# A change to a kernel

A Trainium2 kernel in raw Bass. Each change is traced through the code before it is run; then its result is given, and at the end why.

## The inputs

The reference program's inputs, by name, type and shape:

~~~text
x: float32 [2, 1024, 256]
ctx_1024: float32 [2, 154, 256]
g_xattn: float32 [4]
g_ffn: float32 [4]
L0_xattn_Wq: float32 [256, 256]
L0_xattn_Wk: float32 [256, 256]
L0_xattn_Wv: float32 [256, 256]
L0_xattn_gru_wih: float32 [768, 256]
L0_xattn_gru_whh: float32 [768, 256]
L0_xattn_gru_bih: float32 [768]
L0_xattn_gru_bhh: float32 [768]
L0_xattn_slot_norm_w: float32 [256]
L0_xattn_input_norm_w: float32 [256]
L0_ffn_packed_weight: int32 [16384]
L0_ffn_weight_scale: float32 [1]
L0_ffn_bias: float32 [256]
L1_xattn_wq: float32 [256, 256]
L1_xattn_bq: float32 [256]
L1_xattn_wk: float32 [256, 256]
L1_xattn_bk: float32 [256]
L1_xattn_wv: float32 [256, 256]
L1_xattn_bv: float32 [256]
L1_xattn_wo: float32 [256, 256]
L1_xattn_bo: float32 [256]
L1_ffn_weight: float32 [256, 256]
L1_ffn_aux_weight1: float32 [256, 256]
L1_ffn_aux_weight2: float32 [256, 256]
L1_ffn_bias: float32 [256]
L2_xattn_Wq: float32 [256, 256]
L2_xattn_bq: float32 [256]
L2_xattn_Wk: float32 [256, 256]
L2_xattn_bk: float32 [256]
L2_xattn_Wv: float32 [256, 256]
L2_xattn_bv: float32 [256]
L2_xattn_Wo: float32 [256, 256]
L2_xattn_bo: float32 [256]
L2_ffn_Wr: float32 [8, 256]
L2_ffn_br: float32 [8]
L2_ffn_W1: float32 [8, 1024, 256]
L2_ffn_b1: float32 [8, 1024]
L2_ffn_W2: float32 [8, 256, 1024]
L2_ffn_b2: float32 [8, 256]
L3_xattn_Wq: float32 [256, 256]
L3_xattn_bq: float32 [256]
L3_xattn_Wk: float32 [256, 256]
L3_xattn_bk: float32 [256]
L3_xattn_Wv: float32 [256, 256]
L3_xattn_bv: float32 [256]
L3_ffn_router_w: float32 [32, 256]
L3_ffn_router_bias: float32 [32]
L3_ffn_gate_w: float32 [32, 128, 256]
L3_ffn_up_w: float32 [32, 128, 256]
L3_ffn_down_w: float32 [32, 256, 128]
L3_ffn_sgate_w: float32 [512, 256]
L3_ffn_sup_w: float32 [512, 256]
L3_ffn_sdown_w: float32 [256, 512]
~~~

## The kernel

This version passes the check below. Parts that the changes do not touch are left out, as marked.

~~~python
from contextlib import ExitStack
import concourse.bass as bass
from concourse import mybir
F32 = mybir.dt.float32
BF16 = mybir.dt.bfloat16
I32 = mybir.dt.int32
U32 = mybir.dt.uint32
ALU = mybir.AluOpType
ACT = mybir.ActivationFunctionType
AX = mybir.AxisListType
P = 128
B, S, D, M = 2, 1024, 256, 154
C = D // P
T = B * S // P
GT = 4
GN = GT * P
G = T // GT
GB = G // B
MR = M - P
BM = B * M
# ... lines 21 to 29 left out
LN_EPS, RMS_EPS = 1e-5, 1e-6
RSQRT_MAGIC = 0x5F3759DF
NEWTON = 3
class Chain:
    def __init__(self, eng, sem, per_turn=0, turn=0):
        self.eng, self.sem, self.n = eng, sem, 0
        self.base, self.per_turn = turn * per_turn, per_turn
    def step(self, ins):
        ins.then_inc(self.sem, 1)
        self.n += 1
    def settle(self, n=None):
        self.eng.wait_ge(self.sem, self.base + (self.n if n is None else n))
# ... lines 42 to 45 left out
        self.sem, self.base, n = sem, {}, 0
# ... lines 47 to 60 left out
def build(nc, d, out, last_stage):
    ctx = ExitStack()
    with ctx:
        def sb(name, shape, dt=F32):
            return ctx.enter_context(nc.sbuf_tensor(name, shape, dt))
        def sem(name):
            return ctx.enter_context(nc.semaphore(name))
# ... lines 68 to 70 left out
        bank = [psum[:, i] for i in range(8)]
        x_tok = sb("x_tok", [P, T, D])
        ident = sb("ident", [P, P])
        ones = sb("ones", [P, P])
        ctxT = sb("ctxT", [P, C, BM])
        tanh_g = sb("tanh_g", [P, 8])
        arena = sb("arena", [P, 32768])
# ... lines 78 to 83 left out
            return arena[:, at:at + cols]
        xn = sb("xn", [P, G, GT, D])
        xq = sb("xq", [P, 2, GT * D], BF16)
        xnT = sb("xnT", [P, 2, C, GN])
        stats = sb("stats", [P, 2, GT, 6])
        meanvar = sb("meanvar", [P, 2, GT, 2])
        add_row = sb("add_row", [P, 5, D])
        ident_bf = sb("ident_bf", [P, P], BF16)
        scrap = sb("scrap", [P, 64])
        scraps = iter(range(64))
        def take_wait(dve):
            k = next(scraps)
            dve.memset(scrap[:, k:k + 1], 0.0)
        nwt = sb("nwt", [P, 2, 3, T])
        hT = carve(C * T * P).rearrange("p (c n) -> p c n", c=C)
        wqkv0 = carve(3 * C * D).rearrange("p (w c n) -> p w c n", w=3, c=C)
        wih = carve(C * 3 * D).rearrange("p (c n) -> p c n", c=C)
        whh = carve(C * 3 * D).rearrange("p (c n) -> p c n", c=C)
        vec0 = carve(16 * C).rearrange("p (v c) -> p v c", c=C)
        sq = carve(2 * C * GN).rearrange("p (q c n) -> p q c n", q=2, c=C)
        PnT = carve(C * BM).rearrange("p (c n) -> p c n", c=C)
        kvT = carve(2 * C * BM).rearrange("p (w c n) -> p w c n", w=2, c=C)
        kqT = carve(C * BM).rearrange("p (c n) -> p c n", c=C)
        vW = carve(B * 3 * D).rearrange("p (b n) -> p b n", b=B)
        vWr = carve(B * 3 * D).rearrange("p (b n) -> p b n", b=B)
# ... lines 109 to 114 stand in the diff
        gate_r = carve(2 * GN).rearrange("p (q n) -> p q n", q=2)
        gate_z = carve(2 * GN).rearrange("p (q n) -> p q n", q=2)
        gate_u = carve(2 * GN).rearrange("p (q n) -> p q n", q=2)
        cand = carve(2 * GN).rearrange("p (q n) -> p q n", q=2)
        small = carve(256)
        rms16 = small[:, 0:T]
        mx = small[:, 16:32].rearrange("p (k b q) -> p k b q", k=2, b=B)[:, :, :, 0:2]
# ... lines 122 to 128 stand in the diff
        unpacked = sb("unpacked", [P, C, D // 4], I32)
        tern = sb("tern", [P, C, D], BF16)
        qT = xnT[:].bitcast(BF16)
        wscale = sb("wscale", [P, 1])
        amax = sb("amax", [P, G, 3, GT])
        used[0] = 0
        wmha = carve(2 * 4 * C * D).rearrange("p (l w c n) -> p l w c n", l=2, w=4, c=C)
        vmha = carve(2 * 4 * C).rearrange("p (l v c) -> p l v c", l=2, v=4)
        qhT = carve(2 * C * GN).rearrange("p (u c n) -> p u c n", u=2, c=C)
        keys = carve(C * B * 2 * M).rearrange("p (c b h m) -> p c b h m", c=C, b=B, h=2)
        ctxR = carve(C * B * P).rearrange("p (c b n) -> p c b n", c=C, b=B)
        vals = carve(B * H * P + P)
        valsR = carve(B * 4 * P + P)
        probs = carve(2 * H * M).rearrange("p (u h m) -> p u h m", u=2, h=H)
        probsR = carve(2 * H * 32).rearrange("p (u h m) -> p u h m", u=2, h=H)
        probsT = carve(2 * 20 * P).rearrange("p (u h m) -> p u h m", u=2, h=20)
        headsT = carve(2 * C * GN).rearrange("p (u c n) -> p u c n", u=2, c=C)
        smax = carve(2 * H).rearrange("p (u h) -> p u h", u=2)
        nmax = carve(2 * H).rearrange("p (u h) -> p u h", u=2)
        hsum = carve(2 * H).rearrange("p (u h) -> p u h", u=2)
        rsum = carve(2 * H).rearrange("p (u h) -> p u h", u=2)
        bvrow = carve(C * P).rearrange("p (c n) -> p c n", c=C)
        mask16 = sb("mask16", [P, 2])
        mask32 = sb("mask32", [P, 4])
# ... lines 153 to 177 left out
        vals6 = carve(B * D).rearrange("p (b n) -> p b n", b=B)
        vals6R = carve(B * D).rearrange("p (b n) -> p b n", b=B)
        sc6 = carve(2 * GT * M).rearrange("p (u t m) -> p u t m", u=2, t=GT)
        probs6T = carve(2 * GN).rearrange("p (u n) -> p u n", u=2)
        probs6R = carve(2 * GN).rearrange("p (u n) -> p u n", u=2)
# ... lines 183 to 195 left out
        hshared = arena[:, 30720:30720 + 2048].rearrange("p (h n) -> p h n", n=GN)
# ... lines 197 to 204 left out
        before = sb("before", [P, P], BF16)
# ... lines 206 to 211 left out
        for s_, E_, K_, NT_, region in ((5, E2, 1, NT2, xq[:].rearrange("p u n -> p (u n)").bitcast(F32)),
# ... lines 213 to 218 left out
            route[s_] = dict(
                E=E_, K=K_, NT=NT_,
# ... lines 221 to 241 left out
        def head_steps():
            for n in range(-1, T + 1):
# ... lines 244 to 257 left out
                yield n, ops
# ... lines 259 to 292 left out
        vals_ready = series("vals_ready", {l: B for l in range(2)})
# ... lines 294 to 328 left out
            sem(k) for k in ("scored6", "scores_read6", "max_ready6", "exp_ready6", "turned6", "main_copied6",
                             "rest_copied6", "pv_done6"))
        consts_made = sem("consts_made")
        gains_ready = sem("gains_ready")
        dve_step = sem("dve_step")
        xn_ready = Alternate(series("xn_ready_even", {s: G for s in (0, 2, 4, 6)}), series("xn_ready_odd", {s: G for s in (1, 3, 5, 7)}))
        turned = series("turned", {s: G * C for s in (0, 1, 3, 5, 6, 7)})
        xnT_ready = series("xnT_ready", {s: G * C for s in (0, 1, 3, 5, 6, 7)})
        h_ready = sem("h_ready")
        c_sq = sem("c_sq")
        c_ms = sem("c_ms")
        c_rms = sem("c_rms")
        c_pn = sem("c_pn")
        c_kv = sem("c_kv")
        c_kv_copied = sem("c_kv_copied")
        c_kq = sem("c_kq")
        c_kq_copied = sem("c_kq_copied")
        c_vw = sem("c_vw")
        c_vw_copied = sem("c_vw_copied")
        sq_ready = sem("sq_ready")
        ms_ready = sem("ms_ready")
        diag_ready = sem("diag_ready")
        spread_ready = sem("spread_ready")
        spread_copied = sem("spread_copied")
# ... lines 353 to 363 stand in the diff
        cand_ready = sem("cand_ready")
        slotsT_ready = sem("slotsT_ready")
        x_done = Alternate(series("x_done_even", {s: G for s in (0, 2, 4, 6)}), series("x_done_odd", {s: G for s in (1, 3, 5, 7)}))
        xs5 = nc.dram_tensor("xs5", (NT2 * P, D), F32, kind="Internal").ap()
        ys5 = nc.dram_tensor("ys5", (NT2 * P, D), F32, kind="Internal").ap()
        xs7 = nc.dram_tensor("xs7", (NT4 * P, D), F32, kind="Internal").ap()
        ys7 = nc.dram_tensor("ys7", (NT4 * P, D), F32, kind="Internal").ap()
        block = ctx.enter_context(nc.Block())
        def route_constants_gpsimd(pool):
            pool.memset(zeros[:], 0.0).then_inc(route_consts, 1)
            pool.memset(ones_bf[:], 1.0).then_inc(route_consts, 1)
            pool.iota(iota_e[:], [[1, 32]], base=0, channel_multiplier=0,
                      allow_small_or_imprecise_dtypes=True).then_inc(route_consts, 1)
            pool.iota(iota_n[:], [[1, 96]], base=0, channel_multiplier=0,
                      allow_small_or_imprecise_dtypes=True).then_inc(route_consts, 1)
            pool.wait_ge(route_consts, 2)
            pool.affine_select(before[:], ones_bf[:], [[1, P]], ALU.is_gt, 0.0, base=0,
                               channel_multiplier=-1).then_inc(route_consts, 1)
            pool.affine_select(upto[:, 0], ones_bf[:, 0:32], [[1, 32]], ALU.is_gt, 0.0, base=0,
                               channel_multiplier=-1).then_inc(route_consts, 1)
            pool.affine_select(upto[:, 1], ones_bf[:, 0:32], [[1, 32]], ALU.is_ge, 0.0, base=0,
                               channel_multiplier=-1).then_inc(route_consts, 1)
        def place(s, g):
            if s == 7 and g == 2:
                return xnT_more
            return xnT_last if s == 7 and g == 3 else xnT[:, g % 2]
        def route_tensor(pe, s, wr, wr_loaded, free):
            r = route[s]
            E = r["E"]
# ... lines 393 to 407 left out
            for n in range(T):
                dst = bank[4][:, n * E:(n + 1) * E]
                ins = pe.matmul(dst, before[:], r["any_hot"][:, n], start=True, stop=(n == 0))
                if n:
                    ins = pe.matmul(dst, ones_bf[:], r["earlier"][:, n], start=False, stop=True)
# ... lines 413 to 428 left out
        def route_vector(dve, ch, s, br):
            r = route[s]
            E, K, NT = r["E"], r["K"], r["NT"]
            dve.wait_ge(route_consts, 7)
            for g in range(G):
# ... lines 434 to 452 left out
                with nc.allow_low_precision(reason="sums of zeros and ones"):
# ... lines 454 to 470 left out
            dve.tensor_scalar(r["tiles_b"][0:E], ones[0:E], r["count"][0:E, 0:1], None, ALU.mult).then_inc(tiles_ready.sem, 1)
# ... lines 472 to 506 left out
        def shares_vector(dve, ch):
# ... lines 508 to 515 left out
            ch.step(dve.reciprocal(total[:, 0:T], total[:, 0:T]))
# ... lines 517 to 584 left out
            def step(q, u, first=False):
                sp.wait_ge(*in_turned.at(7, 2 * (q + 1)))
                load(q + 2, u)
                if not first:
                    sp.wait_ge(*out_ready.at(7, q))
                    store(q - 1, 1 - u)
# ... lines 591 to 631 left out
            def step(q, u, turn, first=False):
                now, ahead = experts_of(q), experts_of(q + 1)
                hidden(q + 1, 1 - u, ahead)
                turn_in(u, turn)
                output(q, u, now, first)
                turn_hidden(q + 1, 1 - u)
# ... lines 638 to 735 left out
            def step(q, u, first=False):
                sp.wait_ge(*in_turned.at(5, q + 1))
                load(q + 2, u)
                if not first:
                    sp.wait_ge(*out_ready.at(5, q))
                    store(q - 1, 1 - u)
# ... lines 742 to 783 left out
            def step(i, u, turn):
                now, ahead = expert_of(i), expert_of(i + 1)
                hidden(i + 1, 1 - u, ahead)
                turn_in(u, turn)
                output(i, u, now)
                turn_hidden(i + 1, 1 - u)
# ... lines 790 to 862 left out
        def combine_parts(dve, ch, g):
            dve.wait_ge(gathered5_in[g], 16 * GT)
            for n in range(g * GT, (g + 1) * GT):
# ... lines 866 to 868 left out
                yield
            yield from next_norm_parts(dve, ch, 5, g)
        def single_context_tensor(pe):
# ... lines 872 to 876 left out
            pe.matmul(bank[1][:, 0:3], ones[0:3], max6[0:3, 4:7], start=True, stop=True).then_inc(max_spread, 1)
# ... lines 878 to 884 left out
            for b in range(B):
# ... lines 886 to 889 left out
            for b in range(B):
                for c in range(C):
                    ins = pe.matmul(bank[0][0:MR, b * D:(b + 1) * D], ctxT[:, c, b * M + P:(b + 1) * M], w6[:, 1, c],
# ... lines 893 to 909 left out
        def single_context_vector(dve, ch):
# ... lines 911 to 914 left out
            for c in range(C):
                ch.step(dve.tensor_scalar(bq6[:, c], ones[:], vec6[:, 0, c:c + 1], None, ALU.mult))
# ... lines 917 to 923 left out
            ch.step(dve.reciprocal(max6[:, 12:15], max6[:, 8:11]))
# ... lines 925 to 933 left out
            dve.tensor_copy(vals6R[0:MR].rearrange("p b n -> p (b n)"), bank[0][0:MR]).then_inc(ctx6_ready, 1)
# ... lines 935 to 939 left out
        def single_tensor(pe):
            def scores(g):
                b = g // GB
# ... lines 943 to 956 left out
            for g in range(G):
                if g + 1 < G:
                    scores(g + 1)
                u, b = g % 2, g // GB
# ... lines 961 to 968 left out
                for t in range(GT):
                    ins = pe.transpose(bank[5][0:MR, t * P:(t + 1) * P], sc6[:, u, t, P:M], ident[:])
# ... lines 971 to 975 left out
                for t in range(GT):
                    dst = bank[6 + t // 2][:, (t % 2) * D:(t % 2 + 1) * D]
                    pe.matmul(dst, probs6T[:, u, t * P:(t + 1) * P], vals6[:, b], start=True, stop=False)
                    ins = pe.matmul(dst, probs6R[0:MR, u, t * P:(t + 1) * P], vals6R[0:MR, b], start=False, stop=True)
# ... lines 980 to 1000 left out
        def single_vector(dve, ch):
            def scores(g):
                u, b = g % 2, g // GB
# ... lines 1004 to 1015 left out
            def finish(g):
                u = g % 2
                dve.wait_ge(exp_ready6, g + 1)
                ch.step(dve.reciprocal(col6[:, u, 3], col6[:, u, 2]))
                yield
                ch.settle()
                ch.step(dve.tensor_scalar(col6[:, u, 3], col6[:, u, 3], gain(6), None, ALU.mult))
                yield
# ... lines 1024 to 1026 left out
                dve.tensor_copy(probs6R[0:MR, u], bank[5][0:MR]).then_inc(rest_copied6, 1)
                yield
                dve.wait_ge(*row_added.at(6, g + 1))
                ch.settle()
                for t in range(GT):
# ... lines 1032 to 1037 left out
                    yield
# ... lines 1039 to 1052 left out
        def rsqrt_newton(ch, v, y, t):
# ... lines 1054 to 1056 left out
            for _ in range(NEWTON):
# ... lines 1058 to 1060 left out
                yield
# ... lines 1062 to 1064 left out
                yield
# ... lines 1066 to 1068 left out
                yield
            ch.settle(k)
        def layer_norm_parts(dve, ch, s, g):
            u = g % 2
            for t in range(GT):
                ch.step(dve.bn_stats(stats[:, u, t], x_tok[:, g * GT + t]))
                k = ch.n
                yield
# ... lines 1077 to 1080 left out
            yield
# ... lines 1082 to 1085 left out
            yield
            ch.settle(k)
            yield from rsqrt_newton(ch, v, y, t_)
            for t in range(GT):
# ... lines 1090 to 1094 left out
                yield
# ... lines 1096 to 1099 left out
        def run(parts, between=()):
            between = iter(between)
            for _ in parts:
# ... lines 1103 to 1112 left out
        def copy_turned(act, s, g, dst):
            for c in range(C):
                act.wait_ge(*turned.at(s, g * C + c + 1))
                act.activation(dst[:, c], bank[c][:], ACT.Copy).then_inc(xnT_ready.sem, 1)
# ... lines 1117 to 1119 left out
        def slot_iterations_gpsimd(pool):
            pool.wait_ge(*xnT_ready.at(0, G * C))
            pool.sem_inc(h_ready, 8)
            def squares(turn, q, first=False):
# ... lines 1124 to 1126 left out
                pool.tensor_tensor(sq[:, q % 2], hT[:, :, q * GN:(q + 1) * GN], hT[:, :, q * GN:(q + 1) * GN],
# ... lines 1128 to 1130 left out
            with pool.Fori(0, ITERS) as it:
                squares(it, G - 1)
                for b in range(B):
                    pool.wait_ge(sinv_ready, it * B + b + 1)
                    if b == 0:
                        pool.wait_ge(h_ready, it * 8 + 8)
                    pool.tensor_tensor(vWs[:, b], vW[:, b], sinv[:, 0, b:b + 1].broadcast_to([P, 3 * D]), ALU.mult)
                    pool.tensor_tensor(vWsr[0:MR, b], vWr[0:MR, b], sinv[0:MR, 1, b:b + 1].broadcast_to([MR, 3 * D]),
                                       ALU.mult).then_inc(vws_ready, 1)
                for q in range(G - 1):
                    squares(it + 1, q)
        def mha_constants_gpsimd(pool):
# ... lines 1143 to 1148 left out
            for c in range(C):
                for b in range(B):
                    pool.tensor_copy(ctxR[:, c, b].rearrange("p (q m) -> p q m", q=4)[:, :, 0:MR],
                                     ctxT[:, c, b * M + P:(b + 1) * M].unsqueeze(1).broadcast_to([P, 4, MR])
                                     ).then_inc(ctxR_made, 1)
        def mha_gpsimd(pool, l, k):
            s = 2 + 2 * l
            for n in range(T):
# ... lines 1157 to 1159 left out
                for half in range(2):
# ... lines 1161 to 1166 left out
                    pool.tensor_tensor(probsR[:, u, hs, 0:MR], probs[:, u, hs, P:M],
                                       rsum[:, u, hs].unsqueeze(2).broadcast_to([P, 8, MR]), ALU.mult).then_inc(half_scaled.sem, 1)
# ... lines 1169 to 1178 left out
        def context_slots_tensor(pe):
            pe.wait_ge(*xnT_ready.at(0, G * C))
            pe.wait_ge(c_sq, 1)
            for c in range(C):
                ins = pe.matmul(bank[0][:, 0:BM], ones[:], sq[:, 0, c, 0:BM], start=(c == 0), stop=(c == C - 1))
# ... lines 1184 to 1199 left out
            for b in range(B):
                for k, (lo, n) in enumerate(((0, P), (P, MR))):
                    j = b * 2 + k
                    if j >= 1:
                        pe.wait_ge(c_vw_copied, j)
                    for h in range(2):
                        for c in range(C):
                            ins = pe.matmul(bank[6 + h][0:n, 0:half], kvT[:, 1, c, b * M + lo:b * M + lo + n],
                                            wih[:, c, h * half:(h + 1) * half], start=(c == 0), stop=(c == C - 1))
                    ins.then_inc(c_vw, 1)
        def slot_iterations_tensor(pe):
            pe.wait_ge(c_kq_copied, C)
            pe.wait_ge(c_vw_copied, 4)
            def square_sums(turn, q):
                pe.wait_ge(sq_ready, turn * G + q + 1)
                for t in range(GT):
                    for c in range(C):
                        ins = pe.matmul(bank[0][:, q * GT + t:q * GT + t + 1], sq[:, q % 2, c, t * P:(t + 1) * P],
                                        ones[:, 0:1], start=(c == 0), stop=(c == C - 1))
                    if t == GT - 1:
                        ins.then_inc(ms_ready, 1)
                    yield
            for q in range(G - 1):
                for _ in square_sums(0, q):
                    pass
            with pe.Fori(0, ITERS) as it:
                def spread_group(q, j):
                    pe.wait_ge(diag_ready, it * 8 + j + 1)
                    if j >= 1:
                        pe.wait_ge(spread_copied, it * 8 + j)
                    pe.matmul(bank[1][:], ones[:], diag[:, q % 2], start=True, stop=True).then_inc(spread_ready, 1)
                for q in range(G):
                    if q == 0:
                        pe.wait_ge(h_ready, it * 8 + 2)
                    elif q == 1:
                        pe.wait_ge(h_ready, it * 8 + 8)
                    elif q == 2:
                        for _ in square_sums(it, G - 1):
                            pass
                    if q == 3:
                        for k in range(G):
                            spread_group(k, k)
                    main, rem = (bank[2 + 2 * (q % 3)], bank[3 + 2 * (q % 3)])
                    if q == 3:
                        pe.wait_ge(scores_scaled, it * 8 + 2)
                    b = q // GB
                    for dst, lo, n in ((main, 0, P), (rem, P, MR)):
                        for c in range(C):
                            ins = pe.matmul(dst[0:n, :], kqT[:, c, b * M + lo:b * M + lo + n],
                                            hT[:, c, q * GN:(q + 1) * GN], start=(c == 0), stop=(c == C - 1))
                    ins.then_inc(scores_ready, 1)
                def gate_block(k, cols, w, rhs, start, stop, between):
                    ins = None
                    for n, (lhs, r) in enumerate(zip(w, rhs)):
                        next(between, None)
                        ins = pe.matmul(bank[dict(hn=4, r=5, z=6, xn=7)[k]][:], lhs[:, cols], r,
                                        start=(start and n == 0), stop=(stop and n == len(w) - 1))
                    return ins
                def recurrent_part(q, o, between=iter(())):
                    j = 2 * q + o
                    h = [hT[:, c, q * GN:(q + 1) * GN] for c in range(C)]
                    if j == 0:
                        pe.wait_ge(scores_scaled, it * 8 + 6)
                    for k, gate in (("hn", 2), ("r", 0), ("z", 1)):
                        if j >= 1:
                            pe.wait_ge(gate_read[k], it * 8 + j)
                        cols = slice(gate * D + o * P, gate * D + (o + 1) * P)
                        ins = gate_block(k, cols, [whh[:, c] for c in range(C)], h, True, k == "hn", between)
                        if k == "hn":
                            ins.then_inc(gate_done["hn"], 1)
                def input_part(q, o, between=iter(())):
                    j, b = 2 * q + o, q // GB
                    n0 = (q % GB) * GN
                    e = [e_main[:, b, n0:n0 + GN], e_rem[0:MR, b, n0:n0 + GN]]
                    pe.wait_ge(attn_ready, it * G + q + 1)
                    for k, gate in (("r", 0), ("z", 1), ("xn", 2)):
                        if k == "xn" and j >= 1:
# ... lines 1277 to 1303 stand in the diff
                    sums = square_sums(it + 1, q - 1)
                    recurrent_part(q, 1, sums)
                    input_part(q, 1, sums)
        def finish_slots_tensor(pe):
            for q in range(G):
                pe.wait_ge(h_ready, 8 * ITERS + (2 * q + 2 if q < 2 else 8))
                for half in range(2):
                    k = 2 * q + half
                    for t in range(2):
                        for c in range(C):
                            n0 = q * GN + (half * 2 + t) * P
                            ins = pe.transpose(bank[k][:, t * D + c * P:t * D + (c + 1) * P],
                                               hT[:, c, n0:n0 + P], ident[:])
                    ins.then_inc(slotsT_ready, 1)
        def ternary_tensor(pe):
            pe.wait_ge(consts_made, 3)
            pe.wait_ge(tern_ready, 4)
            for g in range(G):
                u = g % 2
                pe.wait_ge(xq_ready, g + 1)
                if g == 0:
                    pe.wait_ge(*x_done.at(0, 1))
                for c in range(C):
                    if g >= 1:
# ... lines 1328 to 1342 left out
        def mha_context_tensor(pe, l):
# ... lines 1344 to 1351 left out
            pe.wait_ge(ctxR_made, 4 + C * B)
            for b in range(B):
# ... lines 1354 to 1357 left out
            for b in range(B):
# ... lines 1359 to 1372 left out
        def mha_tensor(pe, l):
            s = 2 + 2 * l
            def turn(g):
                pe.wait_ge(*xn_ready.at(s, g + 1))
                for c in range(C):
                    dst = fill_ring(pe, s, ("turn", g, c))
                    for t in range(GT):
                        ins = pe.transpose(dst[:, t * P:(t + 1) * P], xn[:, g, t, c * P:(c + 1) * P], ident[:])
                    ins.then_inc(ring_filled.sem, 1)
            def query(g):
# ... lines 1383 to 1385 left out
                for o in range(C):
                    dst = fill_ring(pe, s, ("query", g, o))
                    for c in range(C):
                        ins = pe.matmul(dst, wmha[:, l, 0, c, o * P:(o + 1) * P], xnT[:, g % 2, c],
                                        start=(c == 0), stop=(c == C - 1))
                    ins.then_inc(ring_filled.sem, 1)
            def score(n, k):
                g, t, b = n // GT, n % GT, n // (GT * GB)
# ... lines 1394 to 1406 left out
            def weights(n, k):
# ... lines 1408 to 1410 left out
                dst = fill_ring(pe, s, ("weights", n, k))
                for j in range(4):
                    src = probs[:, u, 4 * k + j, 0:P] if k < 4 else probsR[:, u, 4 * j:4 * j + 4].rearrange("p h m -> p (h m)")
                    ins = pe.transpose(dst[:, j * P:(j + 1) * P], src, ident[:])
                ins.then_inc(ring_filled.sem, 1)
            def values(n, c):
                g, t, b, u = n // GT, n % GT, n // (GT * GB), n % 2
# ... lines 1418 to 1440 left out
            pe.wait_ge(*vals_ready.at(l, B))
# ... lines 1442 to 1460 left out
            for g in range(G):
                u = g % 2
                turn_group(pe, 3, g)
                pe.wait_ge(*xnT_ready.at(3, (g + 1) * C))
                if g >= 2:
                    pe.wait_ge(tri_summed, g - 1)
                for t in range(GT):
                    for c in range(C):
                        ins = pe.matmul(bank[4 + 2 * u + t // 2][:, (t % 2) * D:(t % 2 + 1) * D],
                                        xnT[:, u, c, t * P:(t + 1) * P], wtri12[:, 1, c], start=(c == 0), stop=(c == C - 1))
                ins.then_inc(project_ready.sem, 1)
        def context_slots_scalar(act):
            for k in range(4):
                act.wait_ge(c_kv, k + 1)
                act.activation(kvT[:, k // 2, k % 2], bank[1 + k][:, 0:BM], ACT.Copy).then_inc(c_kv_copied, 1)
            for o in range(C):
                act.wait_ge(c_kq, o + 1)
                act.activation(kqT[:, o], bank[1 + o][:, 0:BM], ACT.Copy, scale=vec0[:, SLOTW, o:o + 1]).then_inc(c_kq_copied, 1)
            half = 3 * D // 2
            for b in range(B):
                for k, (dst, n) in enumerate(((vW, P), (vWr, MR))):
                    act.wait_ge(c_vw, b * 2 + k + 1)
                    act.activation(dst[0:n, b, 0:half], bank[6][0:n, 0:half], ACT.Copy)
                    act.activation(dst[0:n, b, half:], bank[7][0:n, 0:half], ACT.Copy).then_inc(c_vw_copied, 1)
# ... lines 1485 to 1494 stand in the diff
                    act.activation(e_main[:, b], e_main[:, b], ACT.Exp, bias=mneg[:, 0, b:b + 1], scale=D ** -0.5,
                                   accum_out=ssum[:, 0, b:b + 1]).then_inc(exp_ready, 1)
                    act.activation(e_rem[0:MR, b], e_rem[0:MR, b], ACT.Exp, bias=mneg[0:MR, 1, b:b + 1], scale=D ** -0.5,
                                   accum_out=ssum[0:MR, 1, b:b + 1]).then_inc(exp_ready, 1)
                def gates(q, o):
                    j = 2 * q + o
                    for k, dst, bias, fn in (("hn", gate_u, 5, ACT.Identity), ("r", gate_r, 0, ACT.Tanh),
                                             ("z", gate_z, 1, ACT.Tanh)):
                        act.wait_ge(gate_done[k], it * 8 + j + 1)
                        if k == "hn" and j >= 2:
                            act.wait_ge(h_ready, 8 + it * 8 + j - 1)
                        act.activation(dst[:, o], bank[dict(hn=4, r=5, z=6)[k]][:], fn, bias=bsum[:, bias, o:o + 1],
                                       scale=0.5).then_inc(gate_read[k], 1)
                def candidate(q, o):
# ... lines 1509 to 1526 stand in the diff
                    gates(q, 0)
                    gates(q, 1)
                    candidate(q, 0)
                    candidate(q, 1)
        def ternary_scalar(act):
            for g in range(G):
                if g >= 2:
                    act.wait_ge(*project_ready.at(1, g - 1))
                for c in range(C):
                    act.wait_ge(*turned.at(1, g * C + c + 1))
                    act.activation(qT[:, g % 2, c, 0:GN], bank[c].bitcast(BF16)[:, 0:GN], ACT.Copy).then_inc(xnT_ready.sem, 1)
        def empty_ring(eng, l, op, copy):
            s = 2 + 2 * l
            r = ring[op]
            if (eng is nc.scalar) != (r % 2 == 0):
                return
            src = bank[2 + r % 2]
            eng.wait_ge(*ring_filled.at(s, r + 1))
            if op[0] == "turn":
                g, c = op[1:]
                copy(xnT[:, g % 2, c], src, None).then_inc(ring_read[r % 2].sem, 1)
            elif op[0] == "query":
                g, o = op[1:]
                copy(qhT[:, g % 2, o], src, vmha[:, l, 0, o:o + 1]).then_inc(ring_read[r % 2].sem, 1)
# ... lines 1551 to 1555 left out
        def mha_scalar(act, l):
            s = 2 + 2 * l
            def copy(dst, src, bias):
                if bias is None:
                    return act.activation(dst, src, ACT.Copy)
                return act.activation(dst, src, ACT.Identity, bias=bias)
# ... lines 1562 to 1590 left out
                for o in range(C):
                    act.wait_ge(tri_folded, k * C + o + 1)
                    act.activation(wtri12[:, k, o], bank[2 + o][:, 0:D], ACT.Copy).then_inc(tri_copied, 1)
            for g in range(G + 1):
                if g < G:
                    if g >= 2:
                        act.wait_ge(*project_ready.at(3, g - 1))
                    copy_turned(act, 3, g, xnT[:, g % 2])
                if g >= 1:
                    act.wait_ge(tri_summed, g)
                    r = tri_out[:, (g - 1) % 2]
                    act.activation(r, r, ACT.Tanh).then_inc(tri_tanh, 1)
        def context_slots_vector(dve):
            dve.wait_ge(w0_loaded, 6 * 16)
            ch = Chain(dve, sem("ctx_steps"))
            ch.step(dve.tensor_tensor(bsum[:, 0:2], vec0[:, BIH:BIH + 2], vec0[:, BHH:BHH + 2], ALU.add))
            ch.settle()
            dve.tensor_scalar(bsum[:, 0:2], bsum[:, 0:2], 0.5, None, ALU.mult).then_inc(c_rms, 1)
            dve.tensor_scalar(bsum[:, 5], vec0[:, BHH + 2], 0.5, None, ALU.mult).then_inc(c_rms, 1)
            dve.wait_ge(c_ms, 1)
            v, y, t_ = (spread[:, k, 0:BM] for k in range(3))
            ch.step(dve.tensor_scalar(v, bank[0][:, 0:BM], 1.0 / D, RMS_EPS, ALU.mult, ALU.add))
            ch.settle()
            for _ in rsqrt_newton(ch, v, y, t_):
                pass
# ... lines 1616 to 1622 stand in the diff
                ch = Chain(dve, steps, SLOT_STEPS, it)
                def diagonal(q, col, j):
                    if j >= 2:
                        dve.wait_ge(spread_ready, it * 8 + j - 1)
                    dve.tensor_tensor(diag[:, q % 2].rearrange("p (t n) -> p t n", t=GT),
                                      ident[:].unsqueeze(1).broadcast_to([P, GT, P]),
                                      col.unsqueeze(2).broadcast_to([P, GT, P]), ALU.mult).then_inc(diag_ready, 1)
                dve.wait_ge(ms_ready, it * G + G)
                v, t_ = nwt[:, 0, 0], nwt[:, 0, 2]
                ch.step(dve.tensor_scalar(v, bank[0][:, 0:T], 1.0 / D, RMS_EPS, ALU.mult, ALU.add))
                ch.settle()
                for _ in rsqrt_newton(ch, v, rms16, t_):
                    pass
                for q in range(G):
                    diagonal(q, rms16[:, q * GT:(q + 1) * GT], q)
                def scale_scores(q):
                    b, n0 = q // GB, (q % GB) * GN
                    main, rem = (bank[2 + 2 * (q % 3)], bank[3 + 2 * (q % 3)])
                    dve.wait_ge(scores_ready, it * G + q + 1)
                    dve.wait_ge(spread_copied, it * 8 + q + 1)
                    take_wait(dve)
                    for k, (src, dst, n) in enumerate(((main, e_main, P), (rem, e_rem, MR))):
                        dve.tensor_tensor_reduce(dst[0:n, b, n0:n0 + GN], src[0:n, :], spread[0:n, q], 1.0, -3.0e38,
                                                 ALU.mult, ALU.max, mx[0:n, k, b, q % GB:q % GB + 1]).then_inc(scores_scaled, 1)
                def negated_max(b):
                    dve.wait_ge(scores_scaled, it * 8 + 4 * b + 4)
                    for k, n in enumerate((P, MR)):
                        ch.step(dve.tensor_reduce(mneg[0:n, k, b:b + 1], mx[0:n, k, b], AX.X, ALU.max, negate=True))
                    ch.settle()
                    dve.tensor_scalar(mneg[:, 0, b:b + 1], mneg[:, 0, b:b + 1], D ** -0.5, None, ALU.mult)
                    dve.tensor_scalar(mneg[0:MR, 1, b:b + 1], mneg[0:MR, 1, b:b + 1], D ** -0.5, None,
                                      ALU.mult).then_inc(max_ready, 1)
                def inverse_sums(b):
# ... lines 1656 to 1673 stand in the diff
                def argument(q, o):
                    j = 2 * q + o
                    dve.wait_ge(gate_read["r"], it * 8 + j + 1)
                    ch.step(dve.scalar_tensor_tensor(gate_u[:, o], gate_r[:, o], 1.0, gate_u[:, o], ALU.add, ALU.mult))
                    ch.settle()
                    dve.wait_ge(gate_done["xn"], it * 8 + j + 1)
                    dve.tensor_tensor(cand[:, o], bank[7][:], gate_u[:, o], ALU.add).then_inc(gate_read["xn"], 1)
                def new_slots(q, o):
                    j = 2 * q + o
                    h = hT[:, o, q * GN:(q + 1) * GN]
                    dve.wait_ge(cand_ready, it * 8 + j + 1)
                    dve.wait_ge(gate_read["z"], it * 8 + j + 1)
                    dve.wait_ge(gate_done["xn"], it * 8 + 2 * q + 2)
                    ch.step(dve.tensor_tensor(gate_r[:, o], h, cand[:, o], ALU.subtract))
                    ch.settle()
                    ch.step(dve.scalar_tensor_tensor(gate_r[:, o], gate_z[:, o], 1.0, gate_r[:, o], ALU.add, ALU.mult))
                    ch.settle()
                    dve.scalar_tensor_tensor(h, gate_r[:, o], 0.5, cand[:, o], ALU.mult, ALU.add).then_inc(h_ready, 1)
                scale_scores(0)
                scale_scores(1)
                negated_max(0)
                scale_scores(2)
                scale_scores(3)
# ... lines 1697 to 1707 stand in the diff
                new_slots(0, 0)
                new_slots(0, 1)
                for q in range(1, G):
                    argument(q, 0)
                    argument(q, 1)
                    new_slots(q, 0)
                    new_slots(q, 1)
                ch.close()
        def unpack_ternary_vector(dve):
            dve.wait_ge(w1_loaded, 2 * 16)
            for k in range(4):
                if k:
                    dve.wait_ge(tern_ready, k)
                dve.tensor_scalar(unpacked[:], packed[:], 2 * k, 3, ALU.arith_shift_right,
                                  ALU.bitwise_and).then_inc(unpacked_ready, 1)
                dve.wait_ge(unpacked_ready, k + 1)
                dve.tensor_scalar(tern[:, :, k * 64:(k + 1) * 64], unpacked[:], -1.0, None, ALU.add).then_inc(tern_ready, 1)
        def quantise(dve, ch, g):
            top, scale, back = (amax[:, g, k] for k in range(3))
            dve.wait_ge(*xn_ready.at(1, g + 1))
            ch.step(dve.tensor_reduce(top, xn[:, g], AX.X, ALU.max, apply_absolute_value=True))
            k = ch.n
            yield
            ch.settle(k)
            ch.step(dve.tensor_scalar(top, top, 1e-5, None, ALU.max))
            k = ch.n
            yield
            ch.settle(k)
            ch.step(dve.reciprocal(scale, top))
            k = ch.n
            yield
# ... lines 1739 to 1742 left out
            yield
# ... lines 1744 to 1748 left out
            yield
# ... lines 1750 to 1753 left out
            yield
# ... lines 1755 to 1758 left out
        def finish_slots_vector(dve, ch):
            dve.wait_ge(gains_ready, 1)
            def finish(g):
                for k in (2 * g, 2 * g + 1):
# ... lines 1763 to 1769 left out
                    yield
                yield from next_norm_parts(dve, ch, 0, g)
                if last_stage >= 1:
                    yield from quantise(dve, ch, g)
            for g in range(0, G, 2):
                together(finish(g), finish(g + 1))
        def next_norm_parts(dve, ch, s, g):
            if s < last_stage:
                dve.wait_ge(*x_done.at(s, g + 1))
                yield from layer_norm_parts(dve, ch, s + 1, g)
        def ternary_vector(dve, ch):
            def finish(g):
                dve.wait_ge(*project_ready.at(1, g + 1))
                dve.wait_ge(*row_added.at(1, g + 1))
                for t in range(GT):
# ... lines 1785 to 1789 left out
                    yield
                yield from next_norm_parts(dve, ch, 1, g)
            for g in range(0, G, 2):
                together(finish(g), finish(g + 1))
        def mha_context_vector(dve, ch, l):
# ... lines 1795 to 1810 left out
            for c in range(C):
                dve.tensor_scalar(bvrow[:, c], ones[:], vmha[:, l, 2, c:c + 1], None, ALU.mult).then_inc(bv_ready.sem, 1)
            for o in range(C):
                dve.wait_ge(*context_done.at(l, o + 1))
                for b in range(B):
# ... lines 1816 to 1820 left out
            for b in range(B):
# ... lines 1822 to 1843 left out
        def mha_vector(dve, ch, l):
            s = 2 + 2 * l
            def copy(dst, src, bias):
                if bias is None:
                    return dve.tensor_copy(dst, src)
                return dve.tensor_scalar(dst, src, bias, None, ALU.add)
# ... lines 1850 to 1858 left out
            def inverse_sums(n, half):
                dve.wait_ge(*pair_exp.at(s, 4 * n + 2 * half + 2))
                dve.reciprocal(rsum[:, n % 2, 8 * half:8 * half + 8], hsum[:, n % 2, 8 * half:8 * half + 8]).then_inc(half_sums.sem, 1)
# ... lines 1862 to 1870 left out
            for n, ops in head_steps():
# ... lines 1872 to 1889 left out
                for op in ops:
                    if op[0] == "project":
                        for _ in norm:
                            pass
                        finish(op[1])
                        norm = next_norm_parts(dve, ch, s, op[1])
            for _ in norm:
                pass
        def tri_vector(dve, ch):
            def finish(g):
# ... lines 1900 to 1902 left out
                yield
                yield from next_norm_parts(dve, ch, 3, g)
# ... lines 1905 to 1913 left out
        def _(sp):
# ... lines 1915 to 1975 left out
        def _(pool):
            pool.memset(ones[:], 1.0).then_inc(consts_made, 1)
            pool.wait_ge(consts_made, 1)
            pool.affine_select(ident[:], ones[:], [[-1, P]], ALU.is_equal, 0.0, base=0,
# ... lines 1980 to 2015 left out
        def _(pe):
# ... lines 2017 to 2046 left out
        def _(act):
            act.wait_ge(gains_loaded, 16)
            act.activation(tanh_g[:], tanh_g[:], ACT.Tanh).then_inc(gains_ready, 1)
            for g in range(G):
                copy_turned(act, 0, g, hT[:, :, g * GN:(g + 1) * GN])
# ... lines 2052 to 2073 left out
        def _(dve):
# ... lines 2075 to 2106 left out
def kernel(**inputs):
# ... lines 2108 to 2114 left out
    lay = {
        "x": a["x"].reshape(B * S, D),
# ... lines 2117 to 2151 left out
    out = nc.dram_tensor("out_x", (B * S, D), F32, kind="ExternalOutput").ap()
    build(nc, d, out, LAST)
    r = run_bass_kernel_spmd(nc, [{f"in_{k}": v for k, v in lay.items()}], core_ids=[0])
    return r.results[0]["out_x"].reshape(B, S, D)
~~~

## The check

Each version is built for the chip and then run in the instruction-level simulator with its race detector on. The run must end, and the outputs must be finite and agree with the reference within bounds. A version can fail by a data race, a semaphore race, a deadlock, NaN or inf, wrong values, a read of memory that it has not written, or a refusal by the build. The simulator fills memory that was never written with NaN and refuses most reads of bytes that still belong to an earlier tile.

## Change 1, to the kernel above

~~~diff
--- before.py
+++ after.py
@@ -109,6 +109,7 @@
         vWs = carve(B * 3 * D).rearrange("p (b n) -> p b n", b=B)
         vWsr = carve(B * 3 * D).rearrange("p (b n) -> p b n", b=B)
         diag = carve(2 * GN).rearrange("p (q n) -> p q n", q=2)
+        sinv_rep = diag[:, 0].rearrange("p (k b n) -> p k b n", k=2, b=B)
         spread = carve(G * GN).rearrange("p (q n) -> p q n", q=G)
         e_main = carve(B * S).rearrange("p (b n) -> p b n", b=B)
         e_rem = carve(B * S).rearrange("p (b n) -> p b n", b=B)
@@ -122,7 +123,6 @@
         mneg = small[:, 32:36].rearrange("p (k b) -> p k b", k=2)
         ssum = small[:, 36:40].rearrange("p (k b) -> p k b", k=2)
         sinv = small[:, 40:44].rearrange("p (k b) -> p k b", k=2)
-        rinv = small[:, 48:64]
         bsum = small[:, 64:64 + 8 * C].rearrange("p (v c) -> p v c", c=C)
         BIH, BHH, SLOTW, INW = 0, 3, 6, 7
         packed = sb("packed", [P, C, D // 4], I32)
@@ -353,11 +353,10 @@
         scores_ready = sem("scores_ready")
         scores_scaled = sem("scores_scaled")
         max_ready = sem("max_ready")
-        rinv_ready = sem("rinv_ready")
+        sinv_spread = sem("sinv_spread")
         exp_ready = sem("exp_ready")
         sinv_ready = sem("sinv_ready")
         vws_ready = sem("vws_ready")
-        rowsum_ready = sem("rowsum_ready")
         attn_ready = sem("attn_ready")
         gate_done = {k: sem(f"gate_{k}_done") for k in ("hn", "r", "z", "xn")}
         gate_read = {k: sem(f"gate_{k}_read") for k in ("hn", "r", "z", "xn")}
@@ -1277,27 +1276,23 @@
                             pe.wait_ge(gate_read["xn"], it * 8 + j)
                         cols = slice(gate * D + o * P, gate * D + (o + 1) * P)
                         gate_block(k, cols, [vWs[:, b], vWsr[0:MR, b]], e, k == "xn", True, between).then_inc(gate_done[k], 1)
-                def row_sums(b):
-                    pe.wait_ge(vws_ready, it * B + b + 1)
-                    for t in range(S // P):
-                        col = bank[0][:, T + b * 8 + t:T + b * 8 + t + 1]
-                        pe.matmul(col, e_main[:, b, t * P:(t + 1) * P], sinv[:, 0, b:b + 1], start=True, stop=False)
-                        ins = pe.matmul(col, e_rem[0:MR, b, t * P:(t + 1) * P], sinv[0:MR, 1, b:b + 1],
-                                        start=False, stop=True)
-                        if t == S // P - 1:
-                            ins.then_inc(rowsum_ready, 1)
-                        yield
+                def row_sums(q):
+                    j, b = 4 + q, q // GB
+                    n0 = (q % GB) * GN
+                    pe.wait_ge(sinv_spread, it * B + b + 1)
+                    pe.wait_ge(spread_copied, it * 8 + max(4, j - 1))
+                    dst = bank[(q + 1) % 2][:]
+                    pe.matmul(dst, sinv_rep[:, 0, b], e_main[:, b, n0:n0 + GN], start=True, stop=False)
+                    pe.matmul(dst, sinv_rep[0:MR, 1, b], e_rem[0:MR, b, n0:n0 + GN], start=False,
+                              stop=True).then_inc(spread_ready, 1)
                 recurrent_part(0, 0)
-                for _ in row_sums(0):
-                    pass
-                spread_group(0, 4)
-                spread_group(1, 5)
-                sums = row_sums(1)
-                input_part(0, 0, sums)
-                recurrent_part(0, 1, sums)
+                row_sums(0)
+                row_sums(1)
+                input_part(0, 0)
+                recurrent_part(0, 1)
                 input_part(0, 1)
-                spread_group(2, 6)
-                spread_group(3, 7)
+                row_sums(2)
+                row_sums(3)
                 for q in range(1, G):
                     recurrent_part(q, 0)
                     input_part(q, 0)
@@ -1485,10 +1480,8 @@
         def slot_iterations_scalar(act):
             act.wait_ge(c_rms, 2)
             with act.Fori(0, ITERS) as it:
-                def copy_spread(j, q):
-                    act.wait_ge(spread_ready, it * 8 + j + 1)
-                    if j >= 4:
-                        act.wait_ge(scores_scaled, it * 8 + 2 * q + 2)
+                def copy_spread(q):
+                    act.wait_ge(spread_ready, it * 8 + q + 1)
                     act.activation(spread[:, q], bank[1][:], ACT.Copy).then_inc(spread_copied, 1)
                 def exponentials(b):
                     act.wait_ge(max_ready, it * B + b + 1)
@@ -1509,18 +1502,12 @@
                     j = 2 * q + o
                     act.wait_ge(gate_read["xn"], it * 8 + j + 1)
                     act.activation(cand[:, o], cand[:, o], ACT.Tanh, bias=vec0[:, BIH + 2, o:o + 1]).then_inc(cand_ready, 1)
-                for q in range(GB):
-                    copy_spread(q, q)
-                for q in range(GB, G):
-                    copy_spread(q, q)
+                for q in range(G):
+                    copy_spread(q)
                 exponentials(0)
                 exponentials(1)
-                copy_spread(4, 0)
-                copy_spread(5, 1)
                 gates(0, 0)
                 gates(0, 1)
-                copy_spread(6, 2)
-                copy_spread(7, 3)
                 candidate(0, 0)
                 candidate(0, 1)
                 for q in range(1, G):
@@ -1616,7 +1603,7 @@
             for c in range(C):
                 dve.scalar_tensor_tensor(PnT[:, c], ctxT[:, c], vec0[:, INW, c:c + 1], y, ALU.mult,
                                          ALU.mult).then_inc(c_pn, 1)
-        SLOT_STEPS = 2 + 3 * NEWTON + 2 * 2 + 2 * 1 + 2 * 1 + 8 * 3
+        SLOT_STEPS = 2 + 3 * NEWTON + 2 * 2 + 2 * 1 + 4 * 1 + 8 * 3
         def slot_iterations_vector(dve):
             steps = sem("slot_steps")
             with dve.Fori(0, ITERS) as it:
@@ -1656,18 +1643,18 @@
                     dve.wait_ge(exp_ready, it * 4 + 2 * b + 2)
                     ch.step(dve.reciprocal(sinv[:, 0, b:b + 1], ssum[:, 0, b:b + 1]))
                     dve.reciprocal(sinv[0:MR, 1, b:b + 1], ssum[0:MR, 1, b:b + 1]).then_inc(sinv_ready, 1)
-                def inverse_row_sums(b):
-                    dve.wait_ge(rowsum_ready, it * B + b + 1)
-                    r = rinv[:, b * 8:b * 8 + 8]
-                    ch.step(dve.tensor_scalar(r, bank[0][:, T + b * 8:T + b * 8 + 8], RMS_EPS, None, ALU.add))
                     ch.settle()
-                    dve.reciprocal(r, r).then_inc(rinv_ready, 1)
-                    dve.wait_ge(rinv_ready, it * B + b + 1)
-                    for q in range(b * GB, (b + 1) * GB):
-                        diagonal(q, rinv[:, q * GT:(q + 1) * GT], 4 + q)
+                    dve.wait_ge(sinv_ready, it * B + b + 1)
+                    dve.tensor_scalar(sinv_rep[:, 0, b], ones[:], sinv[:, 0, b:b + 1], None, ALU.mult)
+                    dve.tensor_scalar(sinv_rep[0:MR, 1, b], ones[0:MR], sinv[0:MR, 1, b:b + 1], None,
+                                      ALU.mult).then_inc(sinv_spread, 1)
                 def attention(q):
                     b, n0 = q // GB, (q % GB) * GN
+                    dve.wait_ge(spread_ready, it * 8 + 4 + q + 1)
+                    dve.tensor_scalar(spread[:, q], bank[(q + 1) % 2], RMS_EPS, None, ALU.add).then_inc(spread_copied, 1)
                     dve.wait_ge(spread_copied, it * 8 + 4 + q + 1)
+                    ch.step(dve.reciprocal(spread[:, q], spread[:, q]))
+                    ch.settle()
                     dve.tensor_tensor(e_main[:, b, n0:n0 + GN], e_main[:, b, n0:n0 + GN], spread[:, q], ALU.mult)
                     dve.tensor_tensor(e_rem[0:MR, b, n0:n0 + GN], e_rem[0:MR, b, n0:n0 + GN], spread[0:MR, q],
                                       ALU.mult).then_inc(attn_ready, 1)
@@ -1697,11 +1684,9 @@
                 negated_max(1)
                 inverse_sums(0)
                 inverse_sums(1)
-                inverse_row_sums(0)
                 attention(0)
                 attention(1)
                 argument(0, 0)
-                inverse_row_sums(1)
                 argument(0, 1)
                 attention(2)
                 attention(3)
~~~

### Trace

1. Hunks in order.
   - `sinv_rep` becomes a view of `diag[:, 0]` (512 columns as 2x2x128).
   - `rinv` goes.
   - `rinv_ready` and `rowsum_ready` go; `sinv_spread` arrives.
   - PE `row_sums(q)` now writes whole banks 1, 0, 1, 0. It waits on `sinv_spread` and `spread_copied` and increments `spread_ready`. The `spread_group(.., 4..7)` calls go, and `row_sums` is no longer interleaved with the gate matmuls.
   - ACT `copy_spread` runs only for q = 0..3.
   - `SLOT_STEPS` swaps one `2 * 1` for `4 * 1`.
   - DVE `inverse_sums` also writes `sinv_rep`. `inverse_row_sums` goes. `attention` evacuates the bank into `spread[:, q]` and takes its reciprocal.

2. `SLOT_STEPS`. `inverse_sums` keeps one `ch.step` per b, so 2. `inverse_row_sums` had 2, which are gone. `attention` has one `ch.step` (the reciprocal) for each of four q, so 4. The new constant matches. Its `ch.settle()` also covers `sinv[:, 0]`, and the wait on `sinv_ready` at `it * B + b + 1` covers `sinv[0:MR, 1]`, before both are read as scalars.

3. Does `sinv_rep` overwrite a live `diag`? `diag[:, 0]` holds q = 0 and q = 2 for `spread_group`. The DVE write follows `exp_ready`, which ACT increments after `copy_spread(3)`, which waits `spread_ready` 4. All four diagonal matmuls have completed by then. In the other direction, `attention(3)` waits `spread_ready` `it * 8 + 8`, the last `row_sums`, before the next turn's `diagonal` writes. Rows MR and up of k = 1 are never written through `sinv_rep`, and the matmul reads only `sinv_rep[0:MR, 1, b]`. Closed both ways.

4. Are banks 0 and 1 free for `row_sums`? The `spread_copied` thresholds for q = 0..3 in turn 0 are 4, 4, 5, 6.
   - q = 0 writes bank 1 after ACT's fourth copy.
   - q = 1 writes bank 0. The DVE read of `bank[0][:, 0:T]` precedes its diagonals, which precede those copies.
   - q = 2 reuses bank 1 after count 5, `attention(0)`'s evacuation. q = 3 reuses bank 0 after 6, `attention(1)`'s.
   - The next writer of bank 0 is `square_sums(it + 1, 0)`, which waits `sq_ready`. Squares of new slots need `new_slots(0, ..)`, issued on DVE after `attention(3)`. The Pool wait itself stands in a left-out line.
   
   A `start=True` there clears bits over the whole bank, as the Trainium skill's PSUM page states. No other group is open in bank 0 then, so the sums are unharmed.

5. `spread_copied` now has two incrementers: ACT for counts 1 to 4, DVE for 5 to 8. Can they mix? DVE's first needs `spread_ready` 5, from `row_sums(0)`, which waited for 4. ACT's first in turn 1 needs `spread_ready` 9, and PE's turn-1 `spread_group` needs a turn-1 diagonal, issued by DVE after its fourth evacuation's own wait. The increments stay in order.

6. `attention` itself: `spread[:, q]` held the rms copy, last read by `scale_scores(q)` on the same engine, and all four such calls were issued earlier, with `negated_max(1)` waiting `scores_scaled` 8 in between. The evacuation has one PSUM input and writes fp32 to SBUF, which is legal. DVE waits `spread_copied` for its own write, then the reciprocal, then `settle`, then the products. In-place `e_main` writes are ordered after `row_sums(q)`'s read by `spread_ready`. Dataflow closes.

7. Waits that left with removed blocks. The old `row_sums(b)` began with `pe.wait_ge(vws_ready, it * B + b + 1)`. The new one does not. What guards `vWs`? The writer is Pool: it waits `sinv_ready` at `it * B + b + 1`, writes `vWs[:, b]`, then `vWsr[0:MR, b]` with `.then_inc(vws_ready, 1)`. The reader is PE in `input_part`: `gate_block(k, cols, [vWs[:, b], vWsr[0:MR, b]], e, ...)`. Its waits are `attn_ready` and, for "xn", `gate_read["xn"]`; `recurrent_part` before it waits on `scores_scaled` and `gate_read`.

8. Does an indirect path carry Pool's completion to PE? Turn 0, q = 0: `attn_ready` 1 comes from DVE's `attention(0)`, which waited `spread_ready` 5 (PE) and `spread_copied` 5 (DVE). `spread_ready` 5 came from `row_sums(0)`, which waited `sinv_spread` 1 (DVE) and `spread_copied` 4 (ACT). `sinv_spread` follows `sinv_ready`, a DVE increment. `sinv_ready` releases both Pool and DVE, and the two branches never join before PE reads. No printed wait on `vws_ready` remains, and the PE body from the score matmuls to `input_part` is printed apart from nothing that concerns it. So Pool's write of `vWs[:, 0]` and PE's read in `input_part(0, 0)` are unordered in turn 0. The same holds for b = 1 at q = 2. That is a data race whether or not Pool happens to finish first.

9. Counts on `diag_ready`. `spread_group` still waits `it * 8 + j + 1`, while `diagonal` now runs 4 times a turn instead of 8. Turn 0 needs 1 to 4 and gets 4. Turn 1, j = 0 needs 9. DVE has given 4, then adds j = 0 and j = 1 for 6, and at j = 2 waits `spread_ready` 9, which only PE's `spread_group` would supply. PE and DVE stop there. This is certain if `ITERS` exceeds 1; its value is in a left-out line.

10. Removed waits on ACT: `copy_spread` for j >= 4 waited `scores_scaled`; those calls went, and DVE order replaces them as in step 6. The old `rowsum_ready` and `rinv_ready` have no remaining printed user.

11. Weighing. Two faults stand. The unguarded `vWs`/`vWsr` read occurs in turn 0, by the first `input_part`, with no ordering on any schedule. The `diag_ready` shortfall stops PE only in turn 1. The race is met first, so the race detector should report unordered accesses between Pool and PE on `vWs` before the loop can hang.

Verdict before the run: it fails with a data race (chance of passing: 2 in 100).

### Result

The version failed with a data race.

~~~text
RaceCondition: Single-core race (core 0)
READ(arena) without proper synchronization with prior op WRITE(arena) which is Pool instruction #24, but this READ is only synchronized with Pool instructions through #23.
Prior Instruction I-337 :  PL TensorTensor wait:S[h_ready]>=R[Pool_tmp_322] out=[dt.float32@arena_set+16320:[[32768, 128], [1, 768]]] in=[dt.float32@arena_set+13248:[[32768, 128], [1, 768]], dt.float32@arena_set+30696:[[32768, 128], [0, 768]]] op=AluOpType.mult 
Current Instruction I-1320 :  PE Matmult wait:S[attn_ready]>=R[PE_tmp_1317] out=[dt.float32@psum_set+2560:[[4096, 128], [1, 512]]] in=[dt.float32@arena_set+22464:[[32768, 128], [1, 512]], dt.float32@arena_set+16320:[[32768, 128], [1, 128]]] start_tensor_calc=False stop_tensor_calc=False tile_size=(128, 128) tile_position=(0, 0) 
~~~

## Trying a fix

Steps 7 and 8 found this fault: Pool #24 (I-337) writes `vWs[:, 0]` at arena 16320, and PE's I-1320, waiting only on `attn_ready`, reads it. `input_part` needs `vws_ready`, also covering b = 1. Step 9's `diag_ready` slip is mended too: four increments a turn.

~~~diff
--- before.py
+++ after.py
@@ -1224,5 +1224,5 @@
             with pe.Fori(0, ITERS) as it:
                 def spread_group(q, j):
-                    pe.wait_ge(diag_ready, it * 8 + j + 1)
+                    pe.wait_ge(diag_ready, it * 4 + j + 1)
                     if j >= 1:
                         pe.wait_ge(spread_copied, it * 8 + j)
@@ -1272,4 +1272,5 @@
                     e = [e_main[:, b, n0:n0 + GN], e_rem[0:MR, b, n0:n0 + GN]]
                     pe.wait_ge(attn_ready, it * G + q + 1)
+                    pe.wait_ge(vws_ready, it * B + b + 1)
                     for k, gate in (("r", 0), ("z", 1), ("xn", 2)):
                         if k == "xn" and j >= 1:
~~~

Pool's increment on the `vWsr` product follows both writes, so the wait orders them before the gate matmuls; Pool needs nothing later from PE, so no cycle arises. It also orders Pool's `sinv` reads before DVE's next-turn rewrite, through `gate_done["xn"]`. With a base of 4, `diag_ready` reaches 5 in turn 1, after `attention(3)`. The remaining risk is bank 0, where `square_sums` relies on a left-out Pool wait; this looks minor. Chance of passing: 88 in 100.

The patched version passed the check.

The passing run showed no race on `vWs` and no deadlock. It bears on the `diag_ready` count only if `ITERS`, whose value is in a left-out line, exceeds 1. The patch cures the fault and gives up no part of the change. For b = 1 the wait is likely not needed: PE has that order by q = 2, likely through `sq_ready`. The wait could also stand in `row_sums`, as before. No run tested the `diag_ready` hunk alone, and the patched version was not run on a chip.

## Why change 1 failed

The rule comes from the message and the code: a read must be ordered after another engine's write that it depends on, by a wait on an increment that follows the write's completion, or by a chain of such increments and waits. In the passing kernel the old `row_sums(b)` held that wait for PE. The second rule is that, where a semaphore is not reset between turns, a threshold on it must grow each turn by the number of increments made in a turn; `diag_ready` now gets four.

A chip would be exposed too: the Trainium skill's architecture page calls engines independent processors and unsynced access to the same memory a real hazard. Whether stale `vWs` is read depends on timing.

The trace in hindsight. The forecast was right, and step 8 decided it for batch 0 in turn 0. One sentence of step 8 is false: "The same holds for b = 1 at q = 2." At q = 1 PE runs `square_sums(it + 1, 0)`, whose wait on `sq_ready` needs 5 in turn 0. That count belongs to Pool's `squares(it + 1, 0)`, which Pool issues after the `vWs` and `vWsr` writes of both batches, so the read at q = 2 is ordered (the increment of `sq_ready` itself stands in a left-out line, so this is likely rather than shown).

Step 9's shortfall in `diag_ready` (9 needed, 6 reached) rests on `ITERS` in a left-out line. The failing run stopped at the race, so the deadlock itself was never run; the patched version changes that count to `it * 4`. Step 4's order for bank 0 through `sq_ready` rested partly on a left-out Pool line. The passing run reported nothing there, in the simulator only.

To carry over. When a rewrite deletes a helper that began with a semaphore wait, list the later reads on that engine which relied on the wait, and check that another path from the producing engine still reaches them; recount per-turn thresholds where increments were removed.
